# A change to a kernel

A Trainium2 kernel in Tile for eight cores. Each change is traced through the code before it is run; then its result is given, and at the end why.

## The inputs

From the reference program:

~~~python
kernel_name = 'mk_rec_standalone_d1_rec_r8_2b2dd8'
_drawn_inputs = setup_float32
def setup_float32(seed: int=0):
    np.random.seed(seed)
    _w = jnp.asarray
    def _rec_inputs():
        import jax
        import jax.numpy as jnp
        _rk = jax.random.key(0)
        r_features = jax.random.uniform(jax.random.fold_in(_rk, 1), (1024, 2, 5128), jnp.float32, 0.0, 1)
        r_stm = 0.00782532 + 1.00527 * jax.random.normal(jax.random.fold_in(_rk, 2), (1024, 2, 1), jnp.float32)
        return (r_features, r_stm)
    r_features, r_stm = _rec_inputs()
    def _L0_rec_setup():
        import jax, jax.numpy as jnp
        import numpy as np
        B, P, NUM_FEATURES, M = (512, 2, 5128, 512)
        key = jax.random.key(0)
        ks = jax.random.split(key, 8)
        return {'features': jax.random.uniform(ks[0], (B, P, NUM_FEATURES), dtype=jnp.float32), 'stm': jax.random.normal(ks[1], (B, P, 1), dtype=jnp.float32), 'W_ft': jax.random.normal(ks[2], (M, NUM_FEATURES), dtype=jnp.float32) * 0.01, 'b_ft': jax.random.normal(ks[3], (M,), dtype=jnp.float32) * 0.01, 'W1': jax.random.normal(ks[4], (32, 2 * M), dtype=jnp.float32) * 0.05, 'b1': jax.random.normal(ks[5], (32,), dtype=jnp.float32) * 0.05, 'W2': jax.random.normal(ks[6], (1, 32), dtype=jnp.float32) * 0.1, 'b2': jax.random.normal(ks[7], (1,), dtype=jnp.float32) * 0.1}
    _L0_rec_all = _L0_rec_setup()
    _L0_rec_in = {k: v for k, v in _L0_rec_all.items() if k in ('W_ft', 'b_ft', 'W1', 'b1', 'W2', 'b2')}
    del _L0_rec_all
    return {'r_features': r_features, 'r_stm': r_stm, 'L0_rec_W_ft': _L0_rec_in['W_ft'], 'L0_rec_b_ft': _L0_rec_in['b_ft'], 'L0_rec_W1': _L0_rec_in['W1'], 'L0_rec_b1': _L0_rec_in['b1'], 'L0_rec_W2': _L0_rec_in['W2'], 'L0_rec_b2': _L0_rec_in['b2']}
def setup_float32(seed=0):
    import zlib
    import numpy as np
    out = dict(_drawn_inputs(seed))
    spreads = {}
    factors = {'L0_rec_b_ft': 2.797}
    for name, (base, spread) in spreads.items():
        noise = np.random.default_rng([zlib.crc32(name.encode()), seed]).standard_normal(out[name].shape)
        drawn = base * np.exp(spread * noise) if base else spread * noise
        out[name] = jnp.asarray(drawn.astype(out[name].dtype))
    for name, factor in factors.items():
        out[name] = (out[name] * factor).astype(out[name].dtype)
    return out
def setup_inputs():
    return {k: jnp.asarray(v).astype(jnp.bfloat16) for k, v in setup_float32(0).items()}
~~~

## The kernel

This version passes the check below.

~~~python
from concourse import bass, mybir
from concourse.replica_groups import get_hbm_peer
ALU = mybir.AluOpType
AF = mybir.ActivationFunctionType
BF = mybir.dt.bfloat16
F32 = mybir.dt.float32
ET = mybir.EngineType
HALF = 256
K = 2564
KS = 512
KREM = 4
BLK = 64
KQ = (K - KS - KREM) // 4
CHUNKS = (4, 4)
def input_shard_spec():
    pair = ("core_a", "core_b")
    return {"r_features": (pair, None, "hbm"), "r_stm": (pair, None, None), "L0_rec_W_ft": (None, "hbm")}
def kernel(tc, ins, outs):
    nc = tc.nc
    F = ins["r_features"][:, :, :].rearrange("b p k -> (b p) k")
    W = ins["L0_rec_W_ft"]
    Wg = W[:, :].rearrange("(g r) k -> r g k", r=32)
    W1 = ins["L0_rec_W1"]
    with tc.sbuf_pool(name="sb", bufs=1) as sb, tc.psum_pool(name="ps", bufs=1) as ps:
        accs = [ps.tile([128, 2, HALF], F32, name=f"accs{h}") for h in range(2)]
        acck = [ps.tile([128, HALF], F32, name=f"acck{m}") for m in range(4)]
        tps = [ps.tile([128, HALF], F32, name=f"tps{i}") for i in range(2)]
        last_k = [acck[3][:, 0:128], tps[1][:, 0:128]]
        warm = sb.tile([128, 512], BF, name="warm")
        ident = sb.tile([128, 128], BF, name="ident")
        wn = [sb.tile([128, 4, 256], BF, name=f"wn{i}") for i in range(2)]
        fn = [sb.tile([128, 4, 256], BF, name=f"fn{i}") for i in range(2)]
        wnT = [[[sb.tile([128, 256], BF, name=f"wnT{i}_{h}_{k}") for k in range(2)] for h in range(2)] for i in range(2)]
        fnT = [[sb.tile([128, 2, 256], BF, name=f"fnT{i}_{k}") for k in range(2)] for i in range(2)]
        XF, XW, TF, TW = [], [], [], []
        for c, nb in enumerate(CHUNKS):
            spans = [(b, min(2, nb - b)) for b in range(0, nb, 2)]
            fspans = [[(0, 1), (1, 1)] + spans[1:] if c == 0 else spans, spans]
            XF.append([sb.tile([128, 8, nb * BLK], BF, name=f"xf{c}_{h}") for h in range(2)])
            XW.append([sb.tile([128, 8, nb * BLK], BF, name=f"xw{c}_{h}") for h in range(2)])
            TF.append([[(b, n, sb.tile([128, n, 256, 2], BF, name=f"tf{c}_{h}_{b}")) for b, n in fspans[h]] for h in range(2)])
            TW.append([[(b, n, sb.tile([128, n, 256, 2], BF, name=f"tw{c}_{h}_{b}")) for b, n in spans] for h in range(2)])
        xr = sb.tile([32, 32, 32], BF, name="xr")
        tr0 = sb.tile([32, 1024], BF, name="tr0")
        tr = sb.tile([128, 1024], BF, name="tr")
        TS = [sb.tile([128, n, 256, 2], BF, name=f"ts{b}") for b, n, _ in TF[1][1]]
        x1 = sb.tile([128, 8, 32], BF, name="x1")
        t1 = sb.tile([128, 8, 32], BF, name="t1")
        stmb = sb.tile([128, HALF], BF, name="stmb")
        b1r = sb.tile([1, 32], BF, name="b1r")
        ones = sb.tile([1, 128], BF, name="ones")
        scr = sb.tile([1, 128], BF, name="scr")
        w2b = sb.tile([128, 33], BF, name="w2b")
        send = sb.tile([128, 4, HALF], BF, name="send")
        recvs = [sb.tile([128, HALF], BF, name=f"recvs{i}") for i in range(2)]
        recv = sb.tile([128, 4, HALF], BF, name="recv")
        z = [sb.tile([128, HALF], F32, name=f"z{m}") for m in range(4)]
        u = [sb.tile([128, HALF], BF, name=f"u{m}") for m in range(4)]
        l1x = [sb.tile([128, HALF], BF, name=f"l1x{m}") for m in range(4)]
        l2 = sb.tile([128, 33], BF, name="l2")
        prod = sb.tile([128, 33], BF, name="prod")
        col = sb.tile([128, 32], BF, name="col")
        mine = sb.tile([128, 32], BF, name="mine")
        every = sb.tile([4, 8, 32], BF, name="every")
        l1ps = tps[0][:, 0:32]
        order = {ET.PE, ET.DVE, ET.SP, ET.Activation}
        with (
            tc.collective(replica_groups=[list(range(8))], shared_outs=[recv[:], every[:]], sems=3) as cc,
            tc.manual_schedule(engines=order),
            nc.allow_non_contiguous_dma(reason="small parameter loads"),
        ):
            *got, done = cc.sems
            nc.vector.memset(warm[:], 0.0)
            nc.gpsimd.memset(ident[:], 1.0)
            nc.gpsimd.affine_select(out=ident[:], in_=ident[:], compare_op=ALU.is_equal, fill=0.0, base=0,
                                    pattern=[[-1, 128]], channel_multiplier=1)
            nc.gpsimd.memset(xr[:], 0.0)
            nc.gpsimd.memset(tr[:], 0.5)
            nc.gpsimd.memset(XF[0][0][:, 0, 0:1], 0.0)
            nc.gpsimd.dma_start(out=tr[:].rearrange("(q r) n -> q r n", q=4)[:, KREM, 512:1024],
                                in_=ins["L0_rec_b_ft"][:].unsqueeze(0).to_broadcast([4, 512]))
            nc.gpsimd.memset(ones[:], 1.0)
            nc.gpsimd.memset(l2[:], 1.0)
            nc.gpsimd.memset(col[:], 0.0)
            def load_w(eng, c, h, c0, n, qs=range(4)):
                for q in qs:
                    s = KS + KQ * q + c0
                    eng.dma_start(out=XW[c][h][32 * q:32 * q + 32, :, :], in_=Wg[:, 8 * h:8 * h + 8, s:s + n])
            def load_f(c, h, c0, n, qs=range(4)):
                src = Fh[h].rearrange("(g r) k -> r g k", r=32)
                for q in qs:
                    s = KS + KQ * q + c0
                    nc.sync.dma_start(out=XF[c][h][32 * q:32 * q + 32, :, :], in_=src[:, :, s:s + n])
            def natural(x, i):
                return x[:, 256 * i:256 * i + 256].rearrange("(t p) k -> p t k", p=128)
            for t in range(2):
                nc.scalar.dma_start(out=fn[0][:, 2 * t:2 * t + 2, :], in_=natural(F[256 * t:256 * t + 256, :], 0))
            for t in range(2):
                nc.scalar.dma_start(out=wn[0][:, 2 * t:2 * t + 2, :], in_=natural(W[256 * t:256 * t + 256, :], 0))
            nc.scalar.dma_start(out=fn[1][:], in_=natural(F, 1))
            nc.scalar.dma_start(out=wn[1][:], in_=natural(W, 1))
            vpar = nc.vector.snap(nc.vector.partition_id() % 2)
            slots = [nc.vector.snap(256 - vpar * 256), nc.vector.snap(vpar * 256)]
            n = CHUNKS[0] * BLK
            par = nc.sync.snap(nc.sync.partition_id() % 2)
            offs = [nc.sync.snap(HALF - par * HALF), nc.sync.snap(par * HALF)]
            Fh = [F[bass.ds(o, HALF), :] for o in offs]
            load_w(nc.scalar, 0, 0, 0, n)
            load_f(0, 0, 0, n)
            nc.scalar.copy(scr[:], ones[:])
            load_w(nc.sync, 0, 1, 0, n)
            load_f(0, 1, 0, n)
            for h in range(2):
                nc.sync.dma_start(out=xr[:, 8 * h:8 * h + 8, 0:KREM], in_=Fh[h].rearrange("(g r) k -> r g k", r=32)[:, :, K - KREM:K])
            nc.sync.dma_start(out=xr[:, 16:32, 0:KREM], in_=Wg[:, :, K - KREM:K])
            c0, n = n, CHUNKS[1] * BLK
            for q in range(4):
                load_w(nc.sync, 1, 0, c0, n, (q,))
                load_f(1, 0, c0, n, (q,))
            load_w(nc.sync, 1, 1, c0, n)
            load_f(1, 1, c0, n)
            stm = ins["r_stm"][:, :, :].rearrange("b p o -> o (b p)")
            nc.sync.dma_start(out=stmb[:], in_=stm[:, bass.ds(offs[1], HALF)].to_broadcast([128, HALF]))
            nc.sync.dma_start(out=b1r[:], in_=ins["L0_rec_b1"][:].unsqueeze(0))
            nc.sync.dma_start(out=w2b[:, 0:32], in_=ins["L0_rec_W2"][:, :].to_broadcast([128, 32]))
            nc.sync.dma_start(out=w2b[:, 32:33], in_=ins["L0_rec_b2"][:].unsqueeze(1).to_broadcast([128, 1]))
            started = [set(), set()]
            def mm_s(m, lhsT, rhs):
                h = m // 2
                nc.tensor.matmul(accs[h][:, m % 2, :], lhsT=lhsT, rhs=rhs, start=not started[0] & {h}, stop=False, skip_group_check=True)
                started[0].add(h)
            def mm_k(m, lhsT, rhs, last=False):
                if m == 3:
                    for i, acc in enumerate(last_k):
                        nc.tensor.matmul(acc, lhsT=lhsT, rhs=rhs[:, 128 * i:128 * i + 128], start=m not in started[1], stop=last, skip_group_check=True)
                    started[1].add(m)
                    return
                nc.tensor.matmul(acck[m][:], lhsT=lhsT, rhs=rhs, start=m not in started[1], stop=last, skip_group_check=True)
                started[1].add(m)
            def bank(acc):
                return acc.rearrange("p a b -> p (a b)").bitcast(BF) if len(acc.shape) == 3 else acc.bitcast(BF)
            def flip_pe(banks, src, h, dsts, evac=nc.vector.tensor_copy):
                for kt in range(2):
                    out = bank(banks[kt % len(banks)][:])[:, 256 * kt // len(banks) * (len(banks) == 1):][:, :256]
                    for t in range(2):
                        nc.tensor.transpose(out[:, 128 * t:128 * t + 128], src[:, 2 * h + t, 128 * kt:128 * kt + 128], ident[:])
                    if len(banks) == 2:
                        evac(dsts[kt], out)
                if len(banks) == 1:
                    for kt in range(2):
                        evac(dsts[kt], bank(banks[0][:])[:, 256 * kt:256 * kt + 256])
            def flip_w(banks, i, h, **kw):
                flip_pe(banks, wn[i], h, [t[:] for t in wnT[i][h]], **kw)
            def flip_f(banks, i, h):
                flip_pe(banks, fn[i], h, [t[:].rearrange("p s r -> p (s r)")[:, bass.ds(slots[h], 256)] for t in fnT[i]])
            def idle(n):
                for i in range(n):
                    nc.tensor.matmul(acck[3][:], lhsT=warm[:, 0:128], rhs=warm[:, 0:256], start=True, stop=True)
            def flip(dst, src, b, n):
                s = src[:, :, b * BLK:(b + n) * BLK].bitcast(F32).rearrange("p g (b r) -> p b g r", b=n)
                d = dst[:].rearrange("p b n two -> p b (n two)").bitcast(F32).rearrange("p b (g r) -> p b g r", r=32)
                nc.vector.transpose(d, s)
            def mm_nat(mm, i, h, m):
                for kt in range(2):
                    mm(m, wnT[i][m // 2][kt][:, 128 * (m % 2):128 * (m % 2) + 128], fnT[i][kt][:, h, :])
            def flips(dst, src):
                for b, n, t in dst:
                    flip(t, src, b, n)
            idle(9)
            flip_f(acck[0:2], 0, 0)
            flip_f(acck[2:4], 0, 1)
            flip_w(tps, 0, 0)
            flip_w(accs[1:], 0, 1)
            for m in range(4):
                mm_nat(mm_s, 0, 0, m)
            flip_f(tps[:1], 1, 0)
            flip_w(tps[1:], 1, 0)
            flip_f(acck[3:], 1, 1)
            for m in range(3):
                mm_nat(mm_k, 0, 1, m)
            flip_w(tps[:1], 1, 1, evac=nc.scalar.copy)
            for m in range(2):
                mm_nat(mm_s, 1, 0, m)
            for m in range(2):
                mm_nat(mm_k, 1, 1, m)
            for m in (2, 3):
                mm_nat(mm_s, 1, 0, m)
            mm_nat(mm_k, 0, 1, 3)
            for m in (2, 3):
                mm_nat(mm_k, 1, 1, m)
            def block(tiles, b):
                return next(t[:, b - b0] for b0, n, t in tiles if b0 <= b < b0 + n)
            def bulk(mm, c, h, ms, end=False, scaled=False):
                for b0 in range(0, CHUNKS[c], 2):
                    for m in ms:
                        for b in range(b0, min(b0 + 2, CHUNKS[c])):
                            tf = TS[b // 2][:, b % 2] if scaled else block(TF[c][h], b)
                            tw = block(TW[c][m // 2], b)
                            for e in range(2):
                                kw = {"last": True} if end and (b + 1, e) == (CHUNKS[c], 1) else {}
                                mm(m, tw[:, 128 * (m % 2):128 * (m % 2) + 128, e], tf[:, :, e], **kw)
            for c in range(2):
                if c == 0:
                    flips(TW[c][0], XW[c][0])
                    flips(TF[c][0], XF[c][0])
                else:
                    for i in range(2):
                        flips(TW[c][0][i:i + 1], XW[c][0])
                        flips(TF[c][0][i:i + 1], XF[c][0])
                flips(TW[c][1], XW[c][1])
                flips(TF[c][1], XF[c][1])
                if c == 0:
                    nc.vector.transpose(tr0[:], xr[:].rearrange("p g k -> p (g k)"))
                    for q in range(4):
                        nc.vector.tensor_copy(tr[32 * q:32 * q + KREM, :], tr0[0:KREM, :])
                    nc.gpsimd.tensor_copy(x1[:, 0, 0:2], TW[0][0][1][2][:, 0, 0, :])
                    for q in range(4):
                        nc.gpsimd.dma_start(out=x1[32 * q:32 * q + 32, :, :], in_=W1[:, :].rearrange("j (t f) -> j t f", t=8)[:, :, 32 * q:32 * q + 32])
                    nc.vector.transpose(t1[:].rearrange("p t j -> p (t j)"), x1[:].rearrange("p t j -> p (t j)"))
            def rem(mm, h, m, q):
                lo, hi = 32 * q, 32 * q + KREM + 1
                mm(m, tr[lo:hi, 512 + 128 * m:640 + 128 * m], tr[lo:hi, 256 * h:256 * h + 256])
            bulk(mm_s, 0, 0, (0, 1))
            bulk(mm_s, 0, 0, (2, 3))
            bulk(mm_k, 0, 1, range(4))
            for i in range(2):
                rem(mm_s, 0, i, 0)
                rem(mm_s, 0, 2 + i, 1)
                rem(mm_k, 1, 2 * i, 2)
                rem(mm_k, 1, 2 * i + 1, 3)
            nc.vector.tensor_tensor(acck[2][:], acck[2][:], stmb[:], op=ALU.mult)
            cols = [slice(0, 128), slice(128, 256)]
            for acc, c in zip(last_k, cols):
                nc.vector.tensor_tensor(acc, acc, stmb[:, c], op=ALU.mult)
            for (b, n, tf), ts in zip(TF[1][1], TS):
                nc.vector.tensor_tensor(ts[:], tf[:], stmb[:].unsqueeze(1).unsqueeze(3).to_broadcast([128, n, 256, 2]), op=ALU.mult)
            for h in range(2):
                bulk(mm_s, 1, 0, (2 * h, 2 * h + 1))
                nc.scalar.copy(send[:, 2 * h:2 * h + 2, :], accs[h][:, :, :])
            for arm in tc.SwitchCoreId([ET.Pool], n=128):
                peer = get_hbm_peer(arm.pa)
                for h in range(2):
                    cc.remote_dma(recv[:, 2 * h:2 * h + 2, :], send[:, 2 * h:2 * h + 2, :], remote_sem=got[h],
                                  pid=peer.peer_pid, routing_id=peer.peer_routing_id, dma_engine_mask=peer.peer_dma_mask)
            def l1mm(m, last=False):
                for p in range(2):
                    nc.tensor.matmul(l1ps, lhsT=l1x[m][:].rearrange("f (b p) -> f p b", p=2)[:, p, :], rhs=t1[:, 4 * p + m, :],
                                     start=False, stop=last and p == 1)
            def clip(out, x):
                nc.vector.tensor_scalar(out, x, 0.0, 1.0, op0=ALU.max, op1=ALU.min)
            for m in range(3):
                bulk(mm_k, 1, 1, (m,), end=True, scaled=m > 1)
                if m < 2:
                    if m == 0:
                        cc.wait_inc(got[0], 16, acquire=[recv[:, 0:2, :]])
                    nc.vector.tensor_tensor(z[m][:], acck[m][:], recv[:, m, :], op=ALU.add)
                    if m == 1:
                        cc.wait_inc(got[1], 16, acquire=[recv[:, 2:4, :]])
                        for i in (1, 0):
                            nc.gpsimd.tensor_tensor(recvs[i][:], recv[:, 2 + i, :], stmb[:], op=ALU.mult)
                        for acc, c in zip(last_k, cols):
                            nc.vector.tensor_tensor(acc, acc, recvs[1][:, c], op=ALU.add)
                    nc.vector.tensor_tensor(u[m][:], z[m][:], stmb[:], op=ALU.mult)
                    clip(l1x[m][:], u[m][:])
                else:
                    nc.vector.tensor_tensor(u[m][:], acck[m][:], recvs[0][:], op=ALU.add)
            for i, (acc, c) in enumerate(zip(last_k, cols)):
                for (b, n, _), ts, (_, _, tw) in zip(TF[1][1], TS, TW[1][1]):
                    for j in range(n):
                        for e in range(2):
                            nc.tensor.matmul(acc, lhsT=tw[:, j, 128:256, e], rhs=ts[:, j, c, e], start=False,
                                             stop=(b + j + 1, e) == (CHUNKS[1], 1), skip_group_check=True)
                clip(l1x[3][:, c], acc)
                if i == 0:
                    clip(l1x[2][:], u[2][:])
            nc.tensor.matmul(l1ps, lhsT=ones[:], rhs=b1r[:], start=True, stop=False)
            for m in range(4):
                l1mm(m, last=m == 3)
            nc.vector.tensor_scalar(l2[:, 0:32], l1ps, 0.0, 1.0, op0=ALU.max, op1=ALU.min)
            nc.vector.scalar_tensor_tensor(prod[:], l2[:], 1.0, w2b[:], op0=ALU.mult, op1=ALU.mult, accum_out=col[:, 0:1])
            nc.vector.transpose(mine[:], col[:])
            rows = mine[:].rearrange("(q r) f -> q r f", r=32)[:, 0]
            cc.remote_dma_broadcast_einops(every[:], rows, remote_sem=done, repeat="R p f -> S p R f")
            cc.wait_inc(done, 16, acquire=[every[:]])
        nc.sync.dma_start(out=outs[0][:, :].flatten().rearrange("(r q f) -> q r f", r=8, q=4), in_=every[:])
~~~

## The check

Each version is built for the chip and then run in the instruction-level simulator with its race detector on. The run must end, and the outputs must be finite and agree with the reference within bounds. A version can fail by a data race, a semaphore race, a deadlock, NaN or inf, wrong values, a read of memory that it has not written, or a refusal by the build. The simulator fills memory that was never written with NaN and refuses most reads of bytes that still belong to an earlier tile. Tile gives a tile its slot at its first write; tiles of one tag take their slots in the order in which the code first writes them, while other ready work may be reordered; a deadlock over slots is found when the kernel is built.

## Change 1, to the kernel above

~~~diff
--- before.py
+++ after.py
@@ -106,6 +106,8 @@
             offs = [nc.sync.snap(HALF - par * HALF), nc.sync.snap(par * HALF)]
             Fh = [F[bass.ds(o, HALF), :] for o in offs]
             load_w(nc.scalar, 0, 0, 0, n)
+            dst = sb.tile([128, 4, 256], BF, name="dst")
+            nc.scalar.dma_start(out=dst[:].rearrange("(q r) g k -> q (r g) k", q=4), in_=W[0:128, 512:512 + 4 * KQ].rearrange("p (q k) -> q p k", q=4)[:, :, 0:256])
             load_f(0, 0, 0, n)
             nc.scalar.copy(scr[:], ones[:])
             load_w(nc.sync, 0, 1, 0, n)
~~~

### Trace

1. The diff has one hunk. It adds a tile `dst` [128, 4, 256] BF (2048 bytes per partition, own tag in pool `sb`), then one `nc.scalar.dma_start` into it from `W[0:128, 512:512 + 4 * KQ]`, between `load_w(nc.scalar, 0, 0, 0, n)` and `load_f(0, 0, 0, n)`. No PSUM bank, explicit semaphore or existing name changes.

2. Source bounds. `KQ = (2564 - 512 - 4) // 4` = 512, so the columns are 512:2560. The `"hbm"` shard leaves W with 2564 of its 5128 columns, so 2560 is inside, and rows 0:128 are inside 512. `"p (q k) -> q p k"` gives [4, 128, 512], and `[:, :, 0:256]` leaves [4, 128, 256]. For q=0 the columns are 512..767, for q=1 1024..1279, for q=3 2048..2303. The read is legal, and W is an input that nothing writes.

3. Destination shape. `dst[:].rearrange("(q r) g k -> q (r g) k", q=4)` has r=32 and g=4, so (r g)=128 and the view is [4, 128, 256]. The element counts match (131072 each side), and both sides are BF, so no cast is asked of this ACT-issued DMA. Shapes alone raise no objection.

4. Does the destination's second dim stay in one partition? The tile row is 4*256 = 1024 elements. In flat indexing q steps 32*1024 = 32768, r steps 1024 and g steps 256. Since 1024 = 4*256, (r g) folds to step 256, count 128. The view is [[32768, 4], [256, 128], [1, 256]]. Dim 0 names only partitions 0, 32, 64 and 96; the 32 rows of each quadrant are hidden inside dim 1.

5. By hand for q=0: index 0 lands at element 0, index 3 at 768..1023, the end of partition 0's row. Index 4 starts at 1024, which flat indexing would call partition 1. Index 64 starts at 16384, the last at 127*256 = 32512 and ends at 32767. Does the DMA wrap into partition 1 at index 4? The Trainium skill's page on DMA says no: the partition comes from dim 0 only, and a pattern running past its tensor's row continues in the same partition, over whatever is allocated there.

6. Reach of that write: 32768 elements of 2 bytes are 64 KiB in each of partitions 0, 32, 64 and 96, of which only the first 2 KiB belong to `dst`. The other 62 KiB lie past it. The existing `tr[:].rearrange("(q r) n -> q r n", q=4)[:, KREM, 512:1024]` also steps dim 0 by 32 rows, but its remaining dim stays within a row, so it gives no cover.

7. Whose bytes are those? The exact slot order is not printed. XF and XW take 16 KiB each, TF and TW 16 KiB each, and wn, fn, wnT and fnT about 4 KiB each; the remaining tiles are no larger. All are live in the same single-buffer pool. Many are first written after this DMA: `XF[0][0]`, `XW[0][1]`, `XF[0][1]`, the chunk 1 loads, then TW and TF. A 62 KiB run past `dst` very likely meets several of them.

8. Is anything ordering those accesses? Dependencies follow the tile named, and this DMA names `dst` alone. `nc.sync.dma_start(out=XF[c][h]...)` is on another issuing queue, and no data dependency makes it wait for the new DMA. The skill's DMA page says two DMAs have no order without a completion-semaphore wait. A stray write into an XF tile can therefore be unordered both with its load and with the later `nc.vector.transpose`.

9. Never reading `dst` would make a confined write harmless, but the stray bytes fall in tiles the matmuls use. Wrong values could follow; an unordered overlap would be reported before the output comparison.

10. Remaining places: `scr`, `load_f` and the queue order are untouched. The 2 KiB growth is small. The name `dst` at kernel level is shadowed by the parameters of `flip` and `flips`, so no helper changes meaning.

11. Weighing: the deciding fault is the folded `(r g)` dim, which sends 62 KiB per named partition beyond the tile. The skill describes this form as building and running, so the forecast is an unordered overwrite of neighbouring tiles. A refusal of the access pattern by the build, or an out-of-bounds stop, are the nearest alternatives. A pass would need the folded dim to be walked partition by partition, contrary to the chip's rule.

Verdict before the run: it fails with a data race (chance of passing: 23 in 100).

### Result

The version read memory that it had not written, or went out of bounds.

~~~text
concourse.bass_interp.WorkerFailure: Worker process crashed during simulation: 1 (exit code 1), 2 (exit code 1), 3 (exit code 1), 4 (exit code 1), 5 (exit code 1), 6 (exit code 1), 7 (exit code 1), 8 (exit code 1)
Worker 1 raised ValueError: dst_213: access pattern [[32768, 4], [256, 128], [1, 256]] at element offset 0, with 2-byte elements, spans bytes [0, 65536) of each partition, counted from the tensor's first byte there, but the tensor's bytes there are [0, 2048). On trn2 a run past the end does not wrap into the next partition: it lands on whatever is allocated after the tensor in the same one. Keep the access inside the tensor, or allocate one tensor that covers the whole range
(The other workers' errors are in this exception's `raised`, and on stderr.)
~~~

## Trying a fix

Step 4 of the trace found this fault: the message prints its view [[32768, 4], [256, 128], [1, 256]] for `dst`, and step 6's 64 KiB is the span [0, 65536) against the tensor's [0, 2048). The 32 rows of each quadrant must be stepped by dim 0.

~~~diff
--- before.py
+++ after.py
@@ -108,5 +108,6 @@
             load_w(nc.scalar, 0, 0, 0, n)
             dst = sb.tile([128, 4, 256], BF, name="dst")
-            nc.scalar.dma_start(out=dst[:].rearrange("(q r) g k -> q (r g) k", q=4), in_=W[0:128, 512:512 + 4 * KQ].rearrange("p (q k) -> q p k", q=4)[:, :, 0:256])
+            for q in range(4):
+                nc.scalar.dma_start(out=dst[32 * q:32 * q + 32, :, :], in_=W[0:128, KS + KQ * q:KS + KQ * q + 256].rearrange("(r g) k -> r g k", g=4))
             load_f(0, 0, 0, n)
             nc.scalar.copy(scr[:], ones[:])
~~~

Each of the four DMAs now steps one partition at a time over 32 partitions and fills 4 * 256 elements, exactly the 2048 bytes of `dst` there. Source rows 4r + g and columns up to 2304 are inside W, with the order of the change kept. The new risk is three more DMAs on the Activation queue and 2 KiB more SBUF; nothing reads `dst`, and the total stays well below the limit. A pass is likely. Chance of passing: 92 in 100.

The patched version passed the check.

The run confirms that four writes, each inside its 32 partitions and its row, pass the whole check; it does not test the bytes in `dst`, which nothing reads, and the patched version was not run on a chip. This cures the fault and keeps rows 4r + g of W and the block of each q. It gives up the single DMA for four. The 2 KiB of SBUF that the try counts as a new risk were already in change 1; only the three further DMAs are new to the patch. No other printed DMA has the slip.

## Why change 1 failed

The Trainium skill's DMA page decides it: partitions come from dim 0 alone, and later dims step on inside the same partition, past the end of the tile's row where the pattern is longer than that row. Before the change, `load_w` and `load_f` kept inside the row with `32 * q:32 * q + 32` as the tile's dim 0 and one DMA per q. A chip would not stop the old write: it builds, runs and overwrites whatever is allocated after `dst`; which tiles lie there is not printed.

The trace in hindsight. Steps 4 to 6 hold. Step 11 went wrong: it forecast "an unordered overwrite of neighbouring tiles" and ranked "an out-of-bounds stop" as an alternative. It assumed that the checker would execute the stray write and report a collision. The overrun is fixed by the pattern and needs no schedule and no neighbour, while a race needs the slot order that step 7 admits is not printed. The certain fault should have ranked first.

Step 7 lists `XF[0][0]` as first written after this DMA, which is false: `nc.gpsimd.memset(XF[0][0][:, 0, 0:1], 0.0)` stands earlier in the code. Step 9 states as a fact that the stray bytes fall in tiles the matmuls use, which no printed slot order supports.

The races named in steps 8 and 9 were never reported, since the run stopped at the bounds. The patched version stays inside `dst` and cannot have them.

To carry over. When a DMA's SBUF side is rearranged or its pattern is built by hand, compute the span of the dims after the first, here 127*256 + 256 = 32768 elements, add the offset in the row at which the access starts, here 0, and compare the sum with the tile's row, here 1024: if the sum is larger and no dim after the first steps whole partitions, forecast an out-of-bounds access before any race over the neighbours. A folded dim can overrun although its own step, here 256, is less than a row.
